# A change to a kernel

A Trainium2 kernel in Tile for eight cores. Each change is traced through the code before it is run; then its result is given, and at the end why.

## The inputs

From the reference program:

~~~python
kernel_name = 'mk_seq_postln_d1_jaxref_r8_e2594e'
~~~

The reference program's inputs, by name, type and shape, before any split over the cores:

~~~text
L0_attn_x: bfloat16 [4, 512, 128]
L0_attn_Wkqv: bfloat16 [16, 128, 264]
L0_attn_bkqv: bfloat16 [16, 264]
L0_attn_Wp: bfloat16 [128, 128]
L0_attn_bp: bfloat16 [128]
L0_ffn_router_ln_scale: bfloat16 [128]
L0_ffn_router_ln_bias: bfloat16 [128]
L0_ffn_router_w: bfloat16 [8, 128]
L0_ffn_router_b: bfloat16 [8]
L0_ffn_expert_ln_scale: bfloat16 [8, 128]
L0_ffn_expert_ln_bias: bfloat16 [8, 128]
L0_ffn_w1: bfloat16 [8, 512, 128]
L0_ffn_b1: bfloat16 [8, 512]
L0_ffn_w2: bfloat16 [8, 128, 512]
L0_ffn_b2: bfloat16 [8, 128]
~~~

## The kernel

This version passes the check below. Lines that stand in the diff are not repeated here, as marked.

~~~python
# ... lines 1 to 5 stand in the diff
I32 = mybir.dt.int32
# ... lines 7 to 12 stand in the diff
NE = 8
HID = 512
# ... lines 15 to 23 stand in the diff
    nc.vector.tensor_scalar(y[:], seed[:], -1.0, float(0x5F3759DF), op0=ALU.mult, op1=ALU.add)
    cur = y[:].bitcast(F32)
    for it in range(iters):
        t = pool.tile([128, n], F32, name=f"rs_t{it}")
        nc.vector.tensor_tensor(t[:], cur, cur, ALU.mult)
        t2 = pool.tile([128, n], F32, name=f"rs_u{it}")
        nc.vector.scalar_tensor_tensor(t2[:], t[:], -0.5, v, op0=ALU.mult, op1=ALU.mult)
        if it == iters - 1:
            dst = out
        else:
            nt = pool.tile([128, n], F32, name=f"rs_n{it}")
            dst = nt[:]
# ... lines 36 to 341 stand in the diff
~~~

## The check

Each version is built for the chip and then run in the instruction-level simulator with its race detector on. The run must end, and the outputs must be finite and agree with the reference within bounds. A version can fail by a data race, a semaphore race, a deadlock, NaN or inf, wrong values, a read of memory that it has not written, or a refusal by the build. The simulator fills memory that was never written with NaN and refuses most reads of bytes that still belong to an earlier tile. Tile gives a tile its slot at its first write; tiles of one tag take their slots in the order in which the code first writes them, while other ready work may be reordered; a deadlock over slots is found when the kernel is built.

## Change 1, to the kernel above

~~~diff
--- before.py
+++ after.py
@@ -1,5 +1,5 @@
 import concourse.bass as bass
-import concourse.tile as tile
+from contextlib import ExitStack
 from concourse import mybir
 BF = mybir.dt.bfloat16
 F32 = mybir.dt.float32
@@ -7,6 +7,7 @@
 U32 = mybir.dt.uint32
 ALU = mybir.AluOpType
 AF = mybir.ActivationFunctionType
+ET = mybir.EngineType
 D = 128
 NH = 16
 DH = 8
@@ -15,9 +16,18 @@
 SCALE = 1.0 / (128.0 ** 0.5)
 E1 = 1e-5
 E2 = 1e-6
+GROUPS = [list(range(8))]
 def input_shard_spec():
-    return {"L0_attn_x": (("core_a", "core_b"), None, None)}
-def rsqrt_newton(nc, pool, out, v, n, iters=3):
+    ex = ("core_a", "core_b", "hbm")
+    return {
+        "L0_attn_x": (("core_a", "core_b"), None, None),
+        "L0_ffn_expert_ln_scale": (ex, None),
+        "L0_ffn_expert_ln_bias": (ex, None),
+        "L0_ffn_w1": (ex, None, None),
+        "L0_ffn_b1": (ex, None),
+        "L0_ffn_w2": (ex, None, None),
+    }
+def rsqrt_newton(nc, pool, out, v, n, iters=2):
     seed = pool.tile([128, n], I32, name="rs_seed")
     nc.vector.tensor_scalar(seed[:], v.bitcast(I32), 1, None, op0=ALU.logical_shift_right)
     y = pool.tile([128, n], I32, name="rs_y")
@@ -36,306 +46,535 @@
         nc.vector.scalar_tensor_tensor(dst, t2[:], 1.5, cur, op0=ALU.add, op1=ALU.mult)
         cur = dst
 def kernel(tc, ins, outs):
-    nc = tc.nc
-    x = ins["L0_attn_x"][0]
-    Wkqv = ins["L0_attn_Wkqv"]
-    out = outs[0]
-    P = ExitPools(tc)
-    with P as pools:
-        cst, wrk, ps_s, ps_q, ps_pv = pools
-        build(tc, nc, ins, x, Wkqv, out, cst, wrk, ps_s, ps_q, ps_pv)
-class ExitPools:
-    def __init__(self, tc):
-        from contextlib import ExitStack
-        self.tc = tc
-        self.st = ExitStack()
-    def __enter__(self):
-        tc, st = self.tc, self.st
-        st.__enter__()
-        cst = st.enter_context(tc.sbuf_pool(name="cst", bufs=1))
-        wrk = st.enter_context(tc.sbuf_pool(name="wrk", bufs=2))
-        ps_s = st.enter_context(tc.psum_pool(name="ps_s", bufs=2))
-        ps_q = st.enter_context(tc.psum_pool(name="ps_q", bufs=3))
-        ps_pv = st.enter_context(tc.psum_pool(name="ps_pv", bufs=1))
-        return cst, wrk, ps_s, ps_q, ps_pv
-    def __exit__(self, *a):
-        return self.st.__exit__(*a)
-def build(tc, nc, ins, x, Wkqv, out, cst, wrk, ps_s, ps_q, ps_pv):
-    rows = cst.tile([64, 128], BF, name="rows")
-    xT = cst.tile([128, 1, 512], BF, name="xT")
-    wkT = cst.tile([128, 2, 2048], BF, name="wkT")
-    w1T = [cst.tile([128, 1, 2048], BF, name=f"w1T{i}") for i in range(2)]
-    w2T = [cst.tile([128, 4, 512], BF, name=f"w2T{i}") for i in range(2)]
-    wv = cst.tile([128, NH, DH], BF, name="wv")
-    wp = cst.tile([128, 128], BF, name="wp")
-    bprow = cst.tile([1, 128], BF, name="bprow")
-    rbrow = cst.tile([1, NE], BF, name="rbrow")
-    b1row = cst.tile([1, NE * HID], BF, name="b1row")
-    b2row = cst.tile([1, NE * D], BF, name="b2row")
-    wflat = Wkqv.rearrange("h d e -> (h d) e")
-    nc.sync.dma_start_transpose(xT[:], x[:, :])
-    for a, b in ((0, 256), (256, 1024), (1024, 2048)):
-        nc.sync.dma_start_transpose(wkT[:, :, a:b], wflat[a:b, 0:256])
-    w1f = ins["L0_ffn_w1"].rearrange("e h d -> (e h) d")
-    w2f = ins["L0_ffn_w2"].rearrange("e d h -> (e d) h")
-    for i in range(2):
-        nc.sync.dma_start_transpose(w1T[i][:], w1f[2048 * i:2048 * (i + 1), :])
-        nc.sync.dma_start_transpose(w2T[i][:], w2f[512 * i:512 * (i + 1), :])
-    g = nc.gpsimd
-    a = nc.scalar
-    a.dma_start(rows[0:16, :], ins["L0_attn_bkqv"][:, 128:256])
-    a.dma_start(wv[:], Wkqv[:, :, 256:264].rearrange("h d e -> d h e"))
-    g.dma_start(rows[16:24, :], ins["L0_ffn_expert_ln_scale"][:, :])
-    g.dma_start(rows[24:32, :], ins["L0_ffn_expert_ln_bias"][:, :])
-    g.dma_start(rows[32:40, :], ins["L0_ffn_router_w"][:, :])
-    g.dma_start(rows[40:41, :], ins["L0_ffn_router_ln_scale"].rearrange("(a d) -> a d", a=1))
-    g.dma_start(rows[41:42, :], ins["L0_ffn_router_ln_bias"].rearrange("(a d) -> a d", a=1))
-    with nc.allow_non_contiguous_dma(reason="bv row"):
-        g.dma_start(rows[42:43, :].rearrange("a (h e) -> a h e", h=NH),
-                    ins["L0_attn_bkqv"][:, 256:264].rearrange("(a h) e -> a h e", a=1))
-    g.dma_start(wp[:], ins["L0_attn_Wp"][:, :])
-    g.dma_start(bprow[:], ins["L0_attn_bp"].rearrange("(a d) -> a d", a=1))
-    g.dma_start(rbrow[:], ins["L0_ffn_router_b"].rearrange("(a d) -> a d", a=1))
-    g.dma_start(b1row[:], ins["L0_ffn_b1"].rearrange("(a e) h -> a (e h)", a=1))
-    g.dma_start(b2row[:], ins["L0_ffn_b2"].rearrange("(a e) h -> a (e h)", a=1))
-    ident = cst.tile([128, 128], BF, name="ident")
-    ident32 = cst.tile([128, 128], F32, name="ident32")
-    zer = cst.tile([128, 128], F32, name="zer")
-    onesrow = cst.tile([1, 128], BF, name="onesrow")
-    onesrow32 = cst.tile([1, 128], F32, name="onesrow32")
-    mboth = cst.tile([128, 2, 64], BF, name="mboth")
-    mneg = cst.tile([128, 2, 64], BF, name="mneg")
-    iota8 = cst.tile([128, NE], F32, name="iota8")
-    vaug = cst.tile([128, 4, NH, 9], BF, name="vaug")
-    nc.gpsimd.memset(zer[:], 0.0)
-    nc.gpsimd.affine_select(ident32[:], zer[:], pattern=[[-1, 128]], compare_op=ALU.not_equal,
-                            fill=1.0, base=0, channel_multiplier=1)
-    nc.vector.tensor_copy(ident[:], ident32[:])
-    nc.gpsimd.affine_select(mboth[:], zer[:].rearrange("p (a b) -> p a b", a=2),
-                            pattern=[[1, 2], [2, 64]], compare_op=ALU.is_ge,
-                            fill=-30000.0, base=0, channel_multiplier=-1)
-    nc.gpsimd.iota(iota8[:], pattern=[[1, NE]], base=0, channel_multiplier=0,
-                   allow_small_or_imprecise_dtypes=True)
-    nc.vector.memset(onesrow[:], 1.0)
-    nc.vector.memset(onesrow32[:], 1.0)
-    nc.gpsimd.memset(vaug[:, :, :, 8:9], 1.0)
-    j = nc.vector.partition_id() % 2
-    nc.vector.tensor_copy(mneg[:], mboth[:, bass.ds(j, 1), :].to_broadcast([128, 2, 64]))
-    cps = ps_q.tile([128, 64], BF, name="cps", tag="q")
-    nc.tensor.transpose(cps[:, 0:43], rows[0:43, :], ident[0:43, 0:43])
-    colb = cst.tile([128, 43], BF, name="colb")
-    nc.vector.tensor_copy(colb[:], cps[:, 0:43])
-    colf = cst.tile([128, 43], F32, name="colf")
-    nc.vector.tensor_copy(colf[:], cps[:, 0:43])
-    bqT = colb[:, 0:16]
-    lsT = colf[:, 16:24]
-    lbT = colf[:, 24:32]
-    rwT = colf[:, 32:40]
-    rsc = colf[:, 40:41]
-    rbc = colf[:, 41:42]
-    rwS = cst.tile([128, NE], F32, name="rwS")
-    nc.vector.tensor_scalar(rwS[:], rwT, rsc, None, op0=ALU.mult)
-    bvb = cst.tile([128, 128], BF, name="bvb")
-    nc.gpsimd.tensor_copy(bvb[:], colb[:, 42:43].to_broadcast([128, 128]))
-    rcp = ps_q.tile([1, NE], F32, name="rcp", tag="q")
-    nc.tensor.matmul(rcp[:], lhsT=rbc, rhs=rwT, start=True, stop=True)
-    rconst = cst.tile([1, NE], F32, name="rconst")
-    nc.vector.tensor_tensor(rconst[:], rcp[:], rbrow[:], ALU.add)
-    xq = cst.tile([128, 256], BF, name="xq")
-    nc.vector.tensor_copy(xq[:], xT[:, 0, :].rearrange("p (i two) -> p i two", two=2)[:, :, bass.ds(j, 1)]
-                          .rearrange("p i o -> p (i o)"))
-    vps = ps_q.tile([128, 4, 128], F32, name="vps", tag="q")
-    for k in range(4):
-        nc.tensor.matmul(vps[:, k, :], lhsT=xT[:, 0, 128 * k:128 * (k + 1)],
-                         rhs=wv[:].rearrange("p h e -> p (h e)"), start=True, stop=True)
-    nc.scalar.copy(vaug[:, :, :, 0:8], vps[:].rearrange("p k (h e) -> p k h e", h=NH))
-    pv = ps_pv.tile([128, 2, NH, 9], F32, name="pv")
-    qT = [None] * 8
-    c_sb = {}
-    def make_q(pr):
-        mp = ps_q.tile([128, 2, 128], F32, name="mp", tag="q")
+    with ExitStack() as st:
+        Kernel(tc, ins, outs, st).run()
+class Kernel:
+    def __init__(self, tc, ins, outs, st):
+        self.tc, self.nc, self.ins, self.out = tc, tc.nc, ins, outs[0]
+        self.cst = st.enter_context(tc.sbuf_pool(name="cst", bufs=1))
+        self.wrk = st.enter_context(tc.sbuf_pool(name="wrk", bufs=2))
+        self.ps_s = st.enter_context(tc.psum_pool(name="ps_s", bufs=2))
+        self.ps_q = st.enter_context(tc.psum_pool(name="ps_q", bufs=3))
+        self.ps_pv = st.enter_context(tc.psum_pool(name="ps_pv", bufs=1))
+    def c(self, shape, dt, name):
+        return self.cst.tile(shape, dt, name=name)
+    def setup(self):
+        nc, c, ins = self.nc, self.c, self.ins
+        g, a, v = nc.gpsimd, nc.scalar, nc.vector
+        wflat = ins["L0_attn_Wkqv"].rearrange("h d e -> (h d) e")
+        self.xn = c([128, 4, 128], BF, "xn")
+        self.wkT = c([128, 2, 2048], BF, "wkT")
+        self.w1T = c([128, 1, HID], BF, "w1T")
+        self.w2T = c([128, 4, 128], BF, "w2T")
+        self.wv = c([128, NH, DH], BF, "wv")
+        self.wp = c([128, 128], BF, "wp")
+        self.rbb = c([128, NE], BF, "rbb")
+        self.rowsA = c([128, 128], BF, "rowsA")
+        self.rowsB = c([128, 128], BF, "rowsB")
+        self.bppad = c([128, 128], BF, "bppad")
+        self.b1pad = c([128, HID], BF, "b1pad")
+        self.b2pad = c([128, D], BF, "b2pad")
+        self.ident = c([128, 128], BF, "ident")
+        self.ident32 = c([128, 128], F32, "ident32")
+        self.zer = c([128, 128], F32, "zer")
+        self.warm = c([128, 128], BF, "warm")
+        self.eps1 = c([128, 1], F32, "eps1")
+        self.e0 = c([128, 128], BF, "e0")
+        self.e0s = c([128, 128], BF, "e0s")
+        self.cmat = c([128, 128], F32, "cmat")
+        self.iota8 = c([128, NE], F32, "iota8")
+        self.c01 = c([1, 2], F32, "c01")
+        self.vaug = c([128, 4, NH, 9], BF, "vaug")
+        self.xT = c([128, 514], BF, "xT")
+        self.gpad = [c([128, 128], BF, f"gpad{i}") for i in range(2)]
+        self.pA = [c([128, 2, 2, 256], BF, f"pA{i}") for i in range(2)]
+        self.pB = [c([128, 2, 512], BF, f"pB{i}") for i in range(3)]
+        v.memset(self.warm[:], 0.0)
+        v.memset(self.rowsA[:], 0.0)
+        v.memset(self.eps1[:], E1)
+        nc.sync.dma_start(self.xn[:], self.ins["L0_attn_x"][0].rearrange("(k p) d -> p k d", p=128))
+        a.dma_start(self.rowsA[0:16, :], ins["L0_attn_bkqv"][:, 128:256])
+        a.dma_start(self.wv[:], ins["L0_attn_Wkqv"][:, :, 256:264].rearrange("h d e -> d h e"))
+        wk = self.wkT
+        for h0, n in ((0, 2), (2, 6), (8, 8)):
+            nc.sync.dma_start_transpose(wk[:, :, 128 * h0:128 * (h0 + n)],
+                                        wflat[128 * h0:128 * (h0 + n), 0:256])
+        nc.sync.dma_start_transpose(self.w1T[:], ins["L0_ffn_w1"][0])
+        nc.sync.dma_start_transpose(self.w2T[:], ins["L0_ffn_w2"][0])
+        g.memset(self.zer[:], 0.0)
+        g.affine_select(self.ident32[:], self.zer[:], pattern=[[-1, 128]], compare_op=ALU.not_equal,
+                        fill=1.0, base=0, channel_multiplier=1)
+        v.tensor_copy(self.ident[:], self.ident32[:])
+        v.memset(self.xT[:], 0.0)
+        v.memset(self.vaug[:, :, :, 8:9], 1.0)
+        v.memset(self.c01[:, 0:1], 0.0)
+        v.memset(self.c01[:, 1:2], 1.0)
+        pid = v.partition_id()
+        self.j = pid % 2
+        self.joff = (7 - pid) % 2
+        v.tensor_copy(self.vaug[0:1, 0, :, 8:9],
+                      self.c01[:, bass.ds(self.j, 1)].rearrange("p (a b) -> p a b", a=1).to_broadcast([1, NH, 1]))
+        tiny = c([1, 2], F32, "tiny")
+        a.activation(tiny[:], self.c01[:], AF.Exp)
+        g.memset(self.b1pad[:], 0.0)
+        for t_ in (self.rowsB, self.bppad, self.b2pad, self.gpad[0], self.gpad[1]):
+            g.memset(t_[:], 0.0)
+        for t_ in self.pB:
+            g.memset(t_[:, :, 0:64], 0.0)
+        for t_ in self.pA:
+            g.memset(t_[:, :, :, 0:64], 0.0)
+        row = lambda n: ins[n].rearrange("(a d) -> a d", a=1)
+        g.dma_start(self.rowsB[0:1, :], ins["L0_ffn_expert_ln_scale"][:, :])
+        g.dma_start(self.rowsB[1:2, :], ins["L0_ffn_expert_ln_bias"][:, :])
+        g.dma_start(self.b1pad[0:1, :], ins["L0_ffn_b1"][:, :])
+        g.dma_start(self.rowsB[2:10, :], ins["L0_ffn_router_w"][:, :])
+        g.dma_start(self.rowsB[10:11, :], row("L0_ffn_router_ln_scale"))
+        g.dma_start(self.rowsB[11:12, :], row("L0_ffn_router_ln_bias"))
+        with nc.allow_non_contiguous_dma(reason="value bias as one row"):
+            g.dma_start(self.rowsB[12:13, :].rearrange("a (h e) -> a h e", h=NH),
+                        ins["L0_attn_bkqv"][:, 256:264].rearrange("(a h) e -> a h e", a=1))
+        sy = nc.sync
+        sy.dma_start(self.wp[:], ins["L0_attn_Wp"][:, :])
+        sy.dma_start(self.bppad[0:1, :], row("L0_attn_bp"))
+        sy.dma_start(self.rbb[:], row("L0_ffn_router_b").to_broadcast([128, NE]))
+        sy.dma_start(self.b2pad[0:NE, :], ins["L0_ffn_b2"][:, :])
+    def prep_x(self):
+        nc = self.nc
+        self.pvbank = self.ps_pv.tile([128, 512], F32, name="pvbank")
+        self.pv = self.pvbank[:, 0:288].rearrange("p (t h c) -> p t h c", t=2, h=NH)
+        self.cs = {h0: self.c([128, n], F32, f"cs{h0}") for h0, n in ((0, 2), (2, 6), (8, 8))}
+        self.cs_of = {}
+        self.busy(20)
+        xps = self.ps_s.tile([128, 4, 128], BF, name="xps", tag="s")
+        for k in range(4):
+            nc.tensor.transpose(xps[:, k, :], self.xn[:, k, :], self.ident[:])
+        nc.vector.tensor_copy(self.xT[:, bass.ds(self.joff, 512)], xps[:].rearrange("p k n -> p (k n)"))
+        rp = self.ps_q.tile([128, 128], BF, name="rpA", tag="q")
+        nc.tensor.transpose(rp[:], self.rowsA[:], self.ident[:])
+        self.bqT = self.c([128, 16], BF, "bqT")
+        nc.scalar.copy(self.bqT[:], rp[:, 0:16])
+    def busy(self, n):
+        for _ in range(n):
+            self.nc.tensor.matmul(self.pvbank[:, 384:512], lhsT=self.warm[:, 0:128], rhs=self.warm[:, 0:128],
+                                  start=True, stop=True, skip_group_check=True)
+    def xq(self, lo, hi):
+        return self.xT[:, 1 + 2 * lo:2 * hi:2]
+    def make_v(self):
+        nc = self.nc
+        vps = self.ps_q.tile([128, 4, 128], F32, name="vps", tag="q")
+        for k in range(4):
+            nc.tensor.matmul(vps[:, k, :], lhsT=self.xT[:, 128 * k:128 * (k + 1)],
+                             rhs=self.wv[:].rearrange("p h e -> p (h e)"), start=True, stop=True)
+        nc.vector.tensor_copy(self.vaug[:, :, :, 0:8], vps[:].rearrange("p k (h e) -> p k h e", h=NH))
+    def make_c(self, h0, n):
+        nc = self.nc
+        cp = self.ps_q.tile([128, 16], F32, name="cp", tag="q")
+        for i in range(n):
+            h = h0 + i
+            nc.tensor.matmul(cp[:, i:i + 1], lhsT=self.wkT[:, 0, 128 * h:128 * h + 128],
+                             rhs=self.bqT[:, h:h + 1], start=True, stop=True)
+        nc.vector.tensor_copy(self.cs[h0][:], cp[:, 0:n])
+        for i in range(n):
+            self.cs_of[h0 + i] = self.cs[h0][:, i:i + 1]
+    def m_mm(self, dst, h):
+        self.nc.tensor.matmul(dst, lhsT=self.wkT[:, 1, 128 * h:128 * h + 128],
+                              rhs=self.wkT[:, 0, 128 * h:128 * h + 128], start=True, stop=True)
+    def first_m(self):
+        nc = self.nc
+        self.m0 = [self.c([128, 128], BF, f"m0_{i}") for i in range(2)]
+        mp = [self.ps_q.tile([128, 128], F32, name=f"mp0{i}", tag="q") for i in range(2)]
         for i in range(2):
-            h = 2 * pr + i
-            nc.tensor.matmul(mp[:, i, :], lhsT=wkT[:, 1, 128 * h:128 * h + 128],
-                             rhs=wkT[:, 0, 128 * h:128 * h + 128], start=True, stop=True)
-        m_sb = wrk.tile([128, 2, 128], BF, name="m_sb")
-        nc.vector.tensor_copy(m_sb[:], mp[:])
-        cp = ps_q.tile([128, 2, 1], F32, name="cp", tag="q")
+            self.m_mm(mp[i][:], i)
+        nc.vector.tensor_copy(self.m0[0][:], mp[0][:])
+        nc.scalar.copy(self.m0[1][:], mp[1][:])
+    def first_q(self):
+        nc = self.nc
+        qp = [self.ps_q.tile([128, 256], F32, name=f"qp0{i}", tag="q") for i in range(2)]
+        q = [self.c([128, 256], BF, f"q0_{i}") for i in range(2)]
         for i in range(2):
-            h = 2 * pr + i
-            nc.tensor.matmul(cp[:, i, :], lhsT=wkT[:, 0, 128 * h:128 * h + 128],
-                             rhs=bqT[:, h:h + 1], start=True, stop=True)
-        cs = wrk.tile([128, 2, 1], F32, name="cs")
-        nc.vector.tensor_copy(cs[:], cp[:])
-        qp = ps_q.tile([128, 2, 256], F32, name="qp", tag="q")
+            nc.tensor.matmul(qp[i][:], lhsT=self.m0[i][:], rhs=self.xq(0, 256), start=True, stop=True)
+        nc.vector.tensor_scalar(q[0][:], qp[0][:], self.cs_of[0], None, op0=ALU.add)
+        nc.scalar.activation(q[1][:], qp[1][:], AF.Identity, bias=self.cs_of[1])
+        self.qT[0] = [q[0][:], q[1][:]]
+    def make_m(self, pr, act=False):
+        nc = self.nc
+        mp = self.ps_q.tile([128, 256], F32, name="mp", tag="q")
         for i in range(2):
-            nc.tensor.matmul(qp[:, i, :], lhsT=m_sb[:, i, :], rhs=xq[:], start=True, stop=True)
-        q = cst.tile([128, 2, 256], BF, name=f"q{pr}")
-        nc.vector.tensor_tensor(q[:], qp[:], cs[:].to_broadcast([128, 2, 256]), ALU.add)
-        qT[pr] = q
-    def mask_mm(sp_cols, stop=True):
-        nc.tensor.matmul(sp_cols, lhsT=ident[:], rhs=mneg[:], start=False, stop=stop)
-    def attn_A(quad):
-        sp = ps_s.tile([128, 2, 512], F32, name="sA", tag="s")
-        for bk in range(2):
-            pr = 2 * quad + bk
+            self.m_mm(mp[:, 128 * i:128 * i + 128], 2 * pr + i)
+        m = self.wrk.tile([128, 256], BF, name="m_sb")
+        if act:
+            nc.scalar.copy(m[:], mp[:])
+        else:
+            nc.vector.tensor_copy(m[:], mp[:])
+        self.m[pr] = m
+    def make_q(self, pr):
+        nc = self.nc
+        m = self.m[pr]
+        qp = self.ps_q.tile([128, 2, 256], F32, name="qp", tag="q")
+        for i in range(2):
+            nc.tensor.matmul(qp[:, i, :], lhsT=m[:, 128 * i:128 * i + 128], rhs=self.xq(0, 256), start=True, stop=True)
+        q = self.c([128, 2, 256], BF, f"q{pr}")
+        h0 = max(h for h in self.cs if h <= 2 * pr)
+        cs = self.cs[h0][:, 2 * pr - h0:2 * pr - h0 + 2].rearrange("p (a b) -> p a b", b=1)
+        nc.vector.tensor_tensor(q[:], qp[:], cs.to_broadcast([128, 2, 256]), ALU.add)
+        self.qT[pr] = [q[:, 0, :], q[:, 1, :]]
+    KB = (3, 2, 0, 1)
+    def scores(self, u):
+        nc = self.nc
+        kind, n = u
+        sp = self.ps_s.tile([128, 2, 512], F32, name="s" + kind, tag="s")
+        self.sp[u] = sp
+        xk = lambda k: self.xT[:, 128 * k:128 * k + 128]
+        if kind == "A":
+            for bk in range(2):
+                q = self.qT[2 * n + bk]
+                for i in range(2):
+                    o = 192 * i
+                    nc.tensor.matmul(sp[:, bk, o:o + 64], lhsT=xk(1), rhs=q[i][:, 64:128], start=True, stop=True)
+                    nc.tensor.matmul(sp[:, bk, o + 64:o + 192], lhsT=xk(0), rhs=q[i][:, 0:128], start=True, stop=True)
+        else:
+            q = self.qT[n]
             for i in range(2):
-                o = 192 * i
-                nc.tensor.matmul(sp[:, bk, o:o + 128], lhsT=xT[:, 0, 0:128], rhs=qT[pr][:, i, 0:128],
-                                 start=(i == 0), stop=False)
-                nc.tensor.matmul(sp[:, bk, o + 128:o + 192], lhsT=xT[:, 0, 128:256], rhs=qT[pr][:, i, 64:128],
-                                 start=False, stop=False)
-                mask_mm(sp[:, bk, o:o + 256].rearrange("p (r c) -> p r c", r=2)[:, :, 0:64], stop=(i == 1))
-        pA = wrk.tile([128, 2, 2, 192], BF, name="pA")
-        nc.scalar.activation(pA[:], sp[:, :, 0:384].rearrange("p b (i c) -> p b i c", i=2), AF.Exp, scale=SCALE)
-        for bk in range(2):
-            for i in range(2):
-                h = 4 * quad + 2 * bk + i
-                nc.tensor.matmul(pv[:, 0, h, :], lhsT=pA[:, bk, i, 0:128], rhs=vaug[:, 0, h, :],
-                                 start=True, stop=False, skip_group_check=True)
-                nc.tensor.matmul(pv[64:128, 0, h, :], lhsT=pA[:, bk, i, 128:192], rhs=vaug[:, 1, h, :],
-                                 start=False, stop=True, skip_group_check=True)
-    def attn_B(pr):
-        sp = ps_s.tile([128, 2, 512], F32, name="sB", tag="s")
-        for i in range(2):
-            for k in range(3):
-                nc.tensor.matmul(sp[:, i, 128 * k:128 * k + 128], lhsT=xT[:, 0, 128 * k:128 * k + 128],
-                                 rhs=qT[pr][:, i, 128:256], start=(k == 0), stop=False)
-            nc.tensor.matmul(sp[:, i, 384:448], lhsT=xT[:, 0, 384:512], rhs=qT[pr][:, i, 192:256],
-                             start=False, stop=False)
-            mask_mm(sp[:, i, 256:512].rearrange("p (r c) -> p r c", r=2)[:, :, 0:64])
-        pB = wrk.tile([128, 2, 448], BF, name="pB")
-        nc.scalar.activation(pB[:], sp[:, :, 0:448], AF.Exp, scale=SCALE)
-        for i in range(2):
-            h = 2 * pr + i
-            for k in range(3):
-                nc.tensor.matmul(pv[:, 1, h, :], lhsT=pB[:, i, 128 * k:128 * k + 128], rhs=vaug[:, k, h, :],
-                                 start=(k == 0), stop=False, skip_group_check=True)
-            nc.tensor.matmul(pv[64:128, 1, h, :], lhsT=pB[:, i, 384:448], rhs=vaug[:, 3, h, :],
-                             start=False, stop=True, skip_group_check=True)
-    def mid(t):
-        st = {}
+                nc.tensor.matmul(sp[:, i, 0:64], lhsT=xk(3), rhs=q[i][:, 192:256], start=True, stop=True)
+                for n_, k in enumerate(self.KB[1:]):
+                    nc.tensor.matmul(sp[:, i, 64 + 128 * n_:192 + 128 * n_], lhsT=xk(k), rhs=q[i][:, 128:256],
+                                     start=True, stop=True)
+    def exps(self, u):
+        nc = self.nc
+        kind, n = u
+        sp = self.sp[u]
+        lst = self.pA if kind == "A" else self.pB
+        p = lst[self.cnt[kind] % len(lst)]
+        self.cnt[kind] += 1
+        self.pt[u] = p
+        if kind == "A":
+            nc.scalar.activation(p[:, :, :, 64:256], sp[:, :, 0:384].rearrange("p b (i c) -> p b i c", i=2),
+                                 AF.Exp, scale=SCALE)
+            d = p[:].rearrange("p b i c -> p (b i) c")[:, :, 64:192]
+            m = 4
+        else:
+            nc.scalar.activation(p[:, :, 64:512], sp[:, :, 0:448], AF.Exp, scale=SCALE)
+            d = p[:, :, 64:192]
+            m = 2
+        d = d.rearrange("p b (a c) -> p b a c", a=2)
+        nc.gpsimd.affine_select(d, d, pattern=[[0, m], [0, 2], [2, 64]], compare_op=ALU.is_ge,
+                                fill=0.0, base=1, channel_multiplier=-1)
+    def pvs(self, u):
+        nc = self.nc
+        kind, n = u
+        p = self.pt[u]
+        for i in range(4 if kind == "A" else 2):
+            if kind == "A":
+                h = 4 * n + i
+                blocks = [(p[:, i // 2, i % 2, 0:128], 1), (p[:, i // 2, i % 2, 128:256], 0)]
+                t = 0
+            else:
+                h = 2 * n + i
+                blocks = [(p[:, i, 128 * n_:128 * n_ + 128], k) for n_, k in enumerate(self.KB)]
+                t = 1
+            for x_, (lhs, k) in enumerate(blocks):
+                nc.tensor.matmul(self.pv[:, t, h, :], lhsT=lhs, rhs=self.vaug[:, k, h, :],
+                                 start=(x_ == 0), stop=(x_ == len(blocks) - 1), skip_group_check=True)
+    def small(self):
+        nc = self.nc
+        g = nc.gpsimd
+        cps = self.ps_q.tile([128, 128], BF, name="cps", tag="q")
+        nc.tensor.transpose(cps[:], self.rowsB[:], self.ident[:])
+        colf = self.c([128, 16], F32, "colf")
+        nc.vector.tensor_copy(colf[:], cps[:, 0:16])
+        lb128 = self.c([128, 1], F32, "lb128")
+        ae = self.c([128, 128], F32, "ae")
+        self.aeh = self.c([128, 128], BF, "aeh")
+        self.ael = self.c([128, 128], BF, "ael")
+        self.rwS = self.c([128, NE], F32, "rwS")
+        self.bvb = self.c([128, 128], BF, "bvb")
+        self.rbcb = self.c([128, 128], F32, "rbcb")
+        self.rwT = colf[:, 2:10]
+        yield
+        g.tensor_scalar(lb128[:], colf[:, 1:2], 1.0 / 128.0, 0.0, op0=ALU.mult, op1=ALU.add)
+        g.tensor_scalar(ae[:], self.cmat[:], colf[:, 0:1], lb128[:], op0=ALU.mult, op1=ALU.add)
+        yield
+        g.tensor_copy(self.aeh[:], ae[:])
+        g.tensor_tensor(self.ael[:], ae[:], self.aeh[:], ALU.subtract)
+        yield
+        g.tensor_scalar(self.rwS[:], self.rwT, colf[:, 10:11], 0.0, op0=ALU.mult, op1=ALU.add)
+        g.tensor_copy(self.bvb[:], colf[:, 12:13].to_broadcast([128, 128]))
+        yield
+        g.tensor_copy(self.rbcb[:], colf[:, 11:12].to_broadcast([128, 128]))
+        yield
+        rcp = self.ps_q.tile([128, NE], F32, name="rcp", tag="q")
+        nc.tensor.matmul(rcp[:], lhsT=self.rbcb[:], rhs=self.rwT, start=True, stop=True)
+        self.rcb = self.c([128, NE], F32, "rcb")
+        nc.vector.tensor_tensor(self.rcb[:], rcp[:], self.rbb[:], ALU.add)
+    def expert(self):
+        nc = self.nc
+        wps = self.ps_q.tile([128, HID], F32, name="wps", tag="q")
+        nc.tensor.matmul(wps[:], lhsT=self.aeh[:], rhs=self.w1T[:, 0, :], start=True, stop=False)
+        nc.tensor.matmul(wps[:], lhsT=self.ael[:], rhs=self.w1T[:, 0, :], start=False, stop=False)
+        nc.tensor.matmul(wps[:], lhsT=self.e0s[:], rhs=self.b1pad[:], start=False, stop=True)
+        self.w1m = self.c([128, HID], BF, "w1m")
+        nc.vector.tensor_copy(self.w1m[:], wps[:])
+    def mid(self, t):
+        nc, wrk = self.nc, self.wrk
+        v, g = nc.vector, nc.gpsimd
+        pv = self.pv
+        yp = self.ps_q.tile([128, 128], F32, name="yp", tag="q")
+        nc.tensor.matmul(yp[:], lhsT=self.xq(128 * t, 128 * t + 128), rhs=self.ident[:], start=True, stop=False)
+        nc.tensor.matmul(yp[:], lhsT=self.e0[:], rhs=self.bppad[:], start=False, stop=False)
+        nc.tensor.matmul(yp[:], lhsT=self.bvb[:], rhs=self.wp[:], start=False, stop=False)
         rc = wrk.tile([128, NH, 1], F32, name="rc")
-        nc.vector.reciprocal(rc[:], pv[:, t, :, 8:9])
+        v.reciprocal(rc[:], pv[:, t, :, 8:9])
         sa = wrk.tile([128, NH, DH], BF, name="sa")
-        nc.vector.tensor_tensor(sa[:], pv[:, t, :, 0:8], rc[:].to_broadcast([128, NH, DH]), ALU.mult)
-        sp = ps_q.tile([128, 128], BF, name="saTp", tag="q")
-        nc.tensor.transpose(sp[:], sa[:].rearrange("p h e -> p (h e)"), ident[:])
+        v.tensor_tensor(sa[:], pv[:, t, :, 0:8], rc[:].to_broadcast([128, NH, DH]), ALU.mult)
+        yield
+        sp = self.ps_q.tile([128, 128], BF, name="saTp", tag="q")
+        nc.tensor.transpose(sp[:], sa[:].rearrange("p h e -> p (h e)"), self.ident[:])
         saT = wrk.tile([128, 128], BF, name="saT")
-        nc.vector.tensor_copy(saT[:], sp[:])
-        yp = ps_q.tile([128, 128], F32, name="yp", tag="q")
-        nc.tensor.matmul(yp[:], lhsT=xq[:, 128 * t:128 * t + 128], rhs=ident[:], start=True, stop=False)
-        nc.tensor.matmul(yp[:], lhsT=onesrow[:], rhs=bprow[:], start=False, stop=False)
-        nc.tensor.matmul(yp[:], lhsT=bvb[:], rhs=wp[:], start=False, stop=False)
-        nc.tensor.matmul(yp[:], lhsT=saT[:], rhs=wp[:], start=False, stop=True)
+        v.tensor_copy(saT[:], sp[:])
+        yield
+        nc.tensor.matmul(yp[:], lhsT=saT[:], rhs=self.wp[:], start=False, stop=True)
         bs = wrk.tile([128, 6], F32, name="bs")
-        nc.vector.bn_stats(bs[:], yp[:])
+        v.bn_stats(bs[:], yp[:])
         mv = wrk.tile([128, 2], F32, name="mv")
-        nc.vector.bn_aggr(mv[:], bs[:])
+        v.bn_aggr(mv[:], bs[:])
         u = wrk.tile([128, 2], F32, name="u")
-        nc.vector.tensor_scalar(u[:, 0:1], mv[:, 1:2], 1.0, E1, op0=ALU.mult, op1=ALU.add)
-        nc.vector.tensor_scalar(u[:, 1:2], mv[:, 1:2], 1.0 + E2, E1 * E2, op0=ALU.mult, op1=ALU.add)
+        v.tensor_scalar(u[:, 0:1], mv[:, 1:2], 1.0, E1, op0=ALU.mult, op1=ALU.add)
+        v.tensor_scalar(u[:, 1:2], mv[:, 1:2], 1.0 + E2, E1 * E2, op0=ALU.mult, op1=ALU.add)
         r = wrk.tile([128, 2], F32, name="r")
         rsqrt_newton(nc, wrk, r[:], u[:], 2)
-        x1 = cst.tile([128, 128], F32, name=f"x1_{t}")
         xh = wrk.tile([128, 128], F32, name="xh")
-        nc.vector.tensor_scalar(xh[:], yp[:], mv[:, 0:1], r[:, 1:2], op0=ALU.subtract, op1=ALU.mult)
-        nc.vector.tensor_scalar(x1[:], yp[:], mv[:, 0:1], r[:, 0:1], op0=ALU.subtract, op1=ALU.mult)
-        xp = ps_q.tile([128, 128], F32, name="xhTp", tag="q")
-        nc.tensor.transpose(xp[:], xh[:], ident32[:])
+        v.tensor_scalar(xh[:], yp[:], mv[:, 0:1], r[:, 1:2], op0=ALU.subtract, op1=ALU.mult)
+        x1 = self.c([128, 128], F32, f"x1_{t}")
+        self.xhb[t] = self.c([128, 128], BF, f"xhb{t}")
+        yield
+        xp = self.ps_q.tile([128, 128], F32, name="xhTp", tag="q")
+        nc.tensor.transpose(xp[:], xh[:], self.ident32[:])
+        v.tensor_scalar(self.xhb[t][:], xp[:], 1.0, None, op0=ALU.add)
         xhT = wrk.tile([128, 128], F32, name="xhT")
-        nc.vector.tensor_copy(xhT[:], xp[:])
-        z = cst.tile([128, NE, 128], BF, name=f"z{t}")
-        for e in range(NE):
-            eng = nc.vector if e in (0, 4) else nc.gpsimd
-            eng.tensor_scalar(z[:, e, :], xhT[:], lsT[:, e:e + 1], lbT[:, e:e + 1], op0=ALU.mult, op1=ALU.add)
-        lp = ps_q.tile([128, NE], F32, name="lp", tag="q")
-        nc.tensor.matmul(lp[:], lhsT=xhT[:], rhs=rwS[:], start=True, stop=False)
-        nc.tensor.matmul(lp[:], lhsT=onesrow32[:], rhs=rconst[:], start=False, stop=True)
+        v.tensor_copy(xhT[:], xp[:])
+        v.tensor_scalar(x1[:], yp[:], mv[:, 0:1], r[:, 0:1], op0=ALU.subtract, op1=ALU.mult)
+        yield
+        lp = self.ps_q.tile([128, NE], F32, name="lp", tag="q")
+        nc.tensor.matmul(lp[:], lhsT=xhT[:], rhs=self.rwS[:], start=True, stop=True)
         lg = wrk.tile([128, NE], F32, name="lg")
-        nc.vector.tensor_copy(lg[:], lp[:])
+        v.tensor_tensor(lg[:], lp[:], self.rcb[:], ALU.add)
         m8 = wrk.tile([128, 8], F32, name="m8")
         i8 = wrk.tile([128, 8], U32, name="i8")
-        nc.vector.max_with_indices(m8[:], i8[:], lg[:])
+        v.max_with_indices(m8[:], i8[:], lg[:])
+        dm = wrk.tile([128, 1], F32, name="dm")
+        v.tensor_tensor(dm[:], m8[:, 0:1], m8[:, 1:2], ALU.subtract)
         i8f = wrk.tile([128, 2], F32, name="i8f")
-        nc.vector.tensor_copy(i8f[:], i8[:, 0:2])
-        dm = wrk.tile([128, 1], F32, name="dm")
-        nc.vector.tensor_tensor(dm[:], m8[:, 0:1], m8[:, 1:2], ALU.subtract)
+        v.tensor_copy(i8f[:], i8[:, 0:2])
+        yield
         th = wrk.tile([128, 1], F32, name="th")
         nc.scalar.activation(th[:], dm[:], AF.Tanh, scale=0.5)
         gg = wrk.tile([128, 2], F32, name="gg")
-        nc.vector.tensor_scalar(gg[:, 0:1], th[:], 0.5, 0.5, op0=ALU.mult, op1=ALU.add)
-        nc.vector.tensor_scalar(gg[:, 1:2], th[:], -0.5, 0.5, op0=ALU.mult, op1=ALU.add)
+        v.tensor_scalar(gg[:, 0:1], th[:], 0.5, 0.5, op0=ALU.mult, op1=ALU.add)
+        v.tensor_scalar(gg[:, 1:2], th[:], -0.5, 0.5, op0=ALU.mult, op1=ALU.add)
         g1 = wrk.tile([128, NE], F32, name="g1")
-        nc.vector.tensor_scalar(g1[:], iota8[:], i8f[:, 0:1], gg[:, 0:1], op0=ALU.is_equal, op1=ALU.mult)
+        v.tensor_scalar(g1[:], self.iota8[:], i8f[:, 0:1], gg[:, 0:1], op0=ALU.is_equal, op1=ALU.mult)
         g2 = wrk.tile([128, NE], F32, name="g2")
-        nc.vector.tensor_scalar(g2[:], iota8[:], i8f[:, 1:2], gg[:, 1:2], op0=ALU.is_equal, op1=ALU.mult)
-        gt = cst.tile([128, NE], F32, name=f"gt{t}")
-        nc.vector.tensor_tensor(gt[:], g1[:], g2[:], ALU.add)
-        return x1, z, gt
-    def ffn(t, x1, z, gt):
-        acc = x1
-        for ep in range(NE // 2):
-            hp = ps_s.tile([128, 2, 512], F32, name="hp", tag="s")
-            for k in range(2):
-                e = 2 * ep + k
-                for c in range(4):
-                    nc.tensor.matmul(hp[:, k, 128 * c:128 * c + 128],
-                                     lhsT=w1T[e // 4][:, 0, 512 * (e % 4) + 128 * c:512 * (e % 4) + 128 * c + 128],
-                                     rhs=z[:, e, :], start=(c == 0), stop=False)
-                for c in range(4):
-                    nc.tensor.matmul(hp[:, k, 128 * c:128 * c + 128],
-                                     lhsT=b1row[:, 512 * e + 128 * c:512 * e + 128 * c + 128],
-                                     rhs=onesrow[:], start=False, stop=(c == 3))
-            hs = wrk.tile([128, 2, 4, 128], BF, name="hs")
-            nc.scalar.activation(hs[:].rearrange("p k c n -> p k (c n)"), hp[:], AF.Gelu)
-            for k in range(2):
-                e = 2 * ep + k
-                yp = ps_q.tile([128, 128], F32, name="ype", tag="q")
-                nc.tensor.matmul(yp[:], lhsT=onesrow[:], rhs=b2row[:, 128 * e:128 * e + 128], start=True, stop=False)
-                for c in range(4):
-                    nc.tensor.matmul(yp[:], lhsT=hs[:, k, c, :], rhs=w2T[e // 4][:, c, 128 * (e % 4):128 * (e % 4) + 128],
-                                     start=False, stop=(c == 3))
-                na = wrk.tile([128, 128], F32, name=f"acc{t}")
-                nc.vector.scalar_tensor_tensor(na[:], yp[:], gt[:, e:e + 1], acc[:], op0=ALU.mult, op1=ALU.add)
-                acc = na
+        v.tensor_scalar(g2[:], self.iota8[:], i8f[:, 1:2], gg[:, 1:2], op0=ALU.is_equal, op1=ALU.mult)
+        gt = self.c([128, NE], F32, f"gt{t}")
+        v.tensor_tensor(gt[:], g1[:], g2[:], ALU.add)
+        self.gt[t] = gt
+        gp = self.gpad[t]
+        g.tensor_copy(gp[:, 0:NE], gt[:])
+        self.acc[t] = x1
+        yield
+        gtp = self.ps_q.tile([128, 128], BF, name="gtp", tag="q")
+        nc.tensor.transpose(gtp[:], gp[:], self.ident[:])
+        gT = wrk.tile([128, 128], BF, name="gT")
+        v.tensor_copy(gT[:], gtp[:])
+        yield
+        bp2 = self.ps_q.tile([128, 128], F32, name="bp2", tag="q")
+        nc.tensor.matmul(bp2[:], lhsT=gT[:], rhs=self.b2pad[:], start=True, stop=True)
+        acc = wrk.tile([128, 128], F32, name=f"acc{t}")
+        v.tensor_tensor(acc[:], bp2[:], self.acc[t][:], ALU.add)
+        self.acc[t] = acc
+    def w1(self, t, ep):
+        nc = self.nc
+        hp = self.ps_s.tile([128, 2, 512], F32, name="hp", tag="s")
+        for k in range(2):
+            e = 2 * ep + k
+            for cc in range(4):
+                nc.tensor.matmul(hp[:, k, 128 * cc:128 * cc + 128], lhsT=self.w1all[:, e, 128 * cc:128 * cc + 128],
+                                 rhs=self.xhb[t][:], start=True, stop=True)
+        self.hp[t, ep] = hp
+    def gelu(self, t, ep):
+        hs = self.wrk.tile([128, 2, 4, 128], BF, name="hs")
+        self.nc.scalar.activation(hs[:].rearrange("p k c n -> p k (c n)"), self.hp[t, ep][:], AF.Gelu)
+        self.hs[t, ep] = hs
+    def w2(self, t, ep):
+        nc = self.nc
+        hs = self.hs[t, ep]
+        yp = self.ps_q.tile([128, 2, 128], F32, name="ype", tag="q")
+        for k in range(2):
+            e = 2 * ep + k
+            for cc in range(4):
+                nc.tensor.matmul(yp[:, k, :], lhsT=hs[:, k, cc, :], rhs=self.w2all[:, e, 128 * cc:128 * cc + 128],
+                                 start=(cc == 0), stop=(cc == 3))
+        self.yp[t, ep] = yp
+    def stt(self, t, ep):
+        yp = self.yp[t, ep]
+        for k in range(2):
+            e = 2 * ep + k
+            na = self.wrk.tile([128, 128], F32, name=f"acc{t}")
+            self.nc.vector.scalar_tensor_tensor(na[:], yp[:, k, :], self.gt[t][:, e:e + 1], self.acc[t][:],
+                                                op0=ALU.mult, op1=ALU.add)
+            self.acc[t] = na
+    def ln_out(self, t):
+        nc, wrk = self.nc, self.wrk
+        v = nc.vector
+        acc = self.acc[t]
         bs = wrk.tile([128, 6], F32, name="bs")
-        nc.vector.bn_stats(bs[:], acc[:])
+        v.bn_stats(bs[:], acc[:])
         mv = wrk.tile([128, 2], F32, name="mv")
-        nc.vector.bn_aggr(mv[:], bs[:])
-        u = wrk.tile([128, 1], F32, name="u2")
-        nc.vector.tensor_scalar(u[:], mv[:, 1:2], E1, None, op0=ALU.add)
+        v.bn_aggr(mv[:], bs[:])
         r = wrk.tile([128, 1], F32, name="r2")
-        rsqrt_newton(nc, wrk, r[:], u[:], 1)
-        mine = cst.tile([128, 128], BF, name=f"mine{t}")
-        nc.vector.tensor_scalar(mine[:], acc[:], mv[:, 0:1], r[:], op0=ALU.subtract, op1=ALU.mult)
-        return mine
-    for pr in range(4):
-        make_q(pr)
-    attn_A(0)
-    attn_B(0)
-    attn_B(1)
-    attn_A(1)
-    make_q(4)
-    make_q(5)
-    attn_B(2)
-    make_q(6)
-    make_q(7)
-    attn_B(3)
-    attn_A(2)
-    attn_A(3)
-    mA = mid(0)
-    for pr in range(4, 8):
-        attn_B(pr)
-    every = [cst.tile([128, 8, 128], BF, name=f"every{t}") for t in range(2)]
-    oA = ffn(0, *mA)
-    mB = mid(1)
-    oB = ffn(1, *mB)
-    mines = [oA, oB]
-    ov = out.rearrange("b (t p j) d -> t p b j d", t=2, j=2)
-    with tc.collective(replica_groups=[list(range(8))], shared_outs=[every[0][:], every[1][:]], sems=2) as cc:
-        for t in range(2):
-            cc.remote_dma_broadcast_einops(every[t][:], mines[t][:], remote_sem=cc.sems[t], repeat="R p f -> S p R f")
-        for t in range(2):
-            cc.wait_inc(cc.sems[t], 16, acquire=[every[t][:]])
-            nc.sync.dma_start(out=ov[t], in_=every[t][:].rearrange("p (b j) d -> p b j d", j=2))
+        if t == 0:
+            u = wrk.tile([128, 1], F32, name="u2")
+            v.tensor_scalar(u[:], mv[:, 1:2], E1, None, op0=ALU.add)
+            rsqrt_newton(nc, wrk, r[:], u[:], 1)
+        else:
+            sd = wrk.tile([128, 1], F32, name="sd")
+            nc.scalar.activation(sd[:], mv[:, 1:2], AF.Sqrt, bias=self.eps1[:])
+            v.reciprocal(r[:], sd[:])
+        self.mine[t] = self.c([128, 128], BF, f"mine{t}")
+        v.tensor_scalar(self.mine[t][:], acc[:], mv[:, 0:1], r[:], op0=ALU.subtract, op1=ALU.mult)
+    def run(self):
+        tc, nc = self.tc, self.nc
+        self.m, self.qT, self.sp, self.pt, self.cnt = {}, {}, {}, {}, {"A": 0, "B": 0}
+        self.xhb, self.gt, self.acc, self.mine = {}, {}, {}, {}
+        self.hp, self.hs, self.yp = {}, {}, {}
+        with tc.manual_schedule(engines={ET.PE, ET.DVE, ET.Activation, ET.Pool, ET.SP}):
+            self.body()
+    def body(self):
+        tc, nc = self.tc, self.nc
+        self.setup()
+        g = nc.gpsimd
+        g.affine_select(self.e0[:], self.zer[:], pattern=[[0, 128]], compare_op=ALU.not_equal,
+                        fill=1.0, base=0, channel_multiplier=1)
+        g.tensor_scalar(self.e0s[:], self.e0[:], 1.0 / 128.0, 0.0, op0=ALU.mult, op1=ALU.add)
+        g.tensor_scalar(self.cmat[:], self.ident32[:], -1.0 / 128.0, 0.0, op0=ALU.add, op1=ALU.add)
+        g.iota(self.iota8[:], pattern=[[1, NE]], base=0, channel_multiplier=0,
+               allow_small_or_imprecise_dtypes=True)
+        self.prep_x()
+        A, B = (lambda n: ("A", n)), (lambda n: ("B", n))
+        units = [B(0), B(1), A(0), B(2), B(3), A(1), B(4), B(5), A(2), A(3), B(6), B(7)]
+        m_at = {0: 3, 1: 4, 2: 5, 3: 6, 4: 7}
+        q_at = {0: 2, 2: 3, 3: 4, 4: 5, 5: 6, 6: 7}
+        sm = self.small()
+        md = None
+        self.busy(2)
+        self.first_m()
+        self.make_c(0, 2)
+        self.busy(3)
+        self.first_q()
+        self.busy(4)
+        self.make_m(1, act=True)
+        self.scores(units[0])
+        self.make_c(2, 6)
+        self.make_m(2)
+        self.make_q(1)
+        self.make_v()
+        self.w1all = self.c([128, NE, HID], BF, "w1all")
+        self.w2all = self.c([128, NE, HID], BF, "w2all")
+        gather = tc.collective(replica_groups=GROUPS, shared_outs=[self.w1all[:], self.w2all[:]], sems=2)
+        cc = None
+        for i, u in enumerate(units):
+            self.exps(u)
+            if i + 1 < len(units):
+                self.scores(units[i + 1])
+            if i in q_at:
+                self.make_q(q_at[i])
+            if i in m_at:
+                self.make_m(m_at[i])
+            if i >= 1:
+                self.pvs(units[i - 1])
+            if i == 1:
+                cc = gather.__enter__()
+            if i == 0:
+                next(sm)
+                next(sm)
+                next(sm)
+            if i == 3:
+                self.make_c(8, 8)
+                self.expert()
+                next(sm, None)
+            if i == 4:
+                cc.remote_dma_broadcast_einops(self.w1all[:], self.w1m[:], remote_sem=cc.sems[0],
+                                               repeat="R p f -> S p R f")
+                next(sm, None)
+            if i == 5:
+                cc.remote_dma_broadcast_einops(self.w2all[:], self.w2T[:].rearrange("p c d -> p (c d)"),
+                                               remote_sem=cc.sems[1], repeat="R p f -> S p R f")
+                next(sm, None)
+            if i == 10:
+                md = self.mid(0)
+                next(md)
+            if i == 11:
+                next(md)
+                next(md)
+        cc.wait_inc(cc.sems[0], 16, acquire=[self.w1all[:]])
+        cc.wait_inc(cc.sems[1], 16, acquire=[self.w2all[:]])
+        gather.__exit__(None, None, None)
+        self.pvs(units[-1])
+        self.busy(14)
+        next(md)
+        m1 = self.mid(1)
+        next(m1)
+        self.w1(0, 0)
+        next(md)
+        next(m1)
+        self.w1(0, 1)
+        self.gelu(0, 0)
+        next(md)
+        next(m1)
+        self.gelu(0, 1)
+        self.w2(0, 0)
+        next(md)
+        next(m1)
+        self.w1(0, 2)
+        next(md, None)
+        next(m1)
+        self.stt(0, 0)
+        self.gelu(0, 2)
+        self.w2(0, 1)
+        next(m1)
+        self.w1(0, 3)
+        self.stt(0, 1)
+        next(m1)
+        self.gelu(0, 3)
+        self.w2(0, 2)
+        self.w1(1, 0)
+        self.stt(0, 2)
+        next(m1, None)
+        self.gelu(1, 0)
+        self.w2(0, 3)
+        self.w1(1, 1)
+        self.stt(0, 3)
+        self.ln_out(0)
+        self.gelu(1, 1)
+        self.w2(1, 0)
+        self.w1(1, 2)
+        self.stt(1, 0)
+        self.gelu(1, 2)
+        self.w2(1, 1)
+        self.w1(1, 3)
+        self.stt(1, 1)
+        self.gelu(1, 3)
+        self.w2(1, 2)
+        self.stt(1, 2)
+        self.w2(1, 3)
+        self.stt(1, 3)
+        self.ln_out(1)
+        every = [self.c([128, 8, 128], BF, f"every{t}") for t in range(2)]
+        ov = self.out.rearrange("b (t p j) d -> t p b j d", t=2, j=2)
+        with tc.collective(replica_groups=GROUPS, shared_outs=[every[0][:], every[1][:]], sems=2) as cc:
+            for t in range(2):
+                cc.remote_dma_broadcast_einops(every[t][:], self.mine[t][:], remote_sem=cc.sems[t],
+                                               repeat="R p f -> S p R f")
+            for t in range(2):
+                cc.wait_inc(cc.sems[t], 16, acquire=[every[t][:]])
+                nc.sync.dma_start(out=ov[t], in_=every[t][:].rearrange("p (b j) d -> p b j d", j=2))
~~~

### Trace

1. The diff, in order.
- Imports: `concourse.tile` goes, `ExitStack` comes; `ET` and `GROUPS` are added.
- Shard spec: the expert tensors, except `L0_ffn_b2`, become one expert per core. `rsqrt_newton`'s default `iters` goes from 3 to 2; its calls pass their own count.
- `Kernel` replaces `build`. Pools: `cst` 1, `wrk` 2, `ps_s` 2, `ps_q` 3, `ps_pv` 1.
- `setup`: new padded tiles, memsets, DMAs, and an `xT` of 514 columns.
- `prep_x`, `make_c`, `first_m`, `first_q`, `make_m`, `make_q`: the query path, with bias tiles `cs[0]`, `cs[2]`, `cs[8]`.
- `scores`, `exps`, `pvs`: the mask moves to an `affine_select` after Exp.
- `small`, `mid`: generators advanced by `next`; `expert` is called directly.
- `w1`, `gelu`, `w2`, `stt`, `ln_out`: the expert path over gathered `w1all`, `w2all`.
- `run`, `body`: a manual schedule over five engines, and two collectives.

2. PSUM space. `ps_s` tiles are [128, 2, 512] F32, two banks each, times 2 bufs gives 4. `ps_q` tiles are at most 512 F32, one bank, times 3 gives 3. `pvbank` takes 1. The total is 8 of 8, so it fits.

3. Does `busy` disturb `pv`? It writes `pvbank[:, 384:512]` with `start=True`, and the Trainium skill's PSUM page says that this clears the written-bits of the whole bank, not its data. Its calls come before the first `pvs`, and once more at `self.busy(14)`, after `self.pvs(units[-1])`. No `pv` group is open at either point. Inside `pvs` each head's blocks run from start to stop before the next head starts, so no partial sum is lost.

4. Shifted `xT`. `joff = (7 - pid) % 2` is 1 for an even core and 0 for an odd one. `xq(0, 256)` is `1:512:2`, 256 columns. On an even core column 1 holds x[0], on an odd core x[1]; both are the core's own rows. On an even core column 0 is the zero from `v.memset(self.xT[:], 0.0)`. Its value row is zero and its denominator entry is set from `c01[j]` = 0, so the padding key adds nothing. The mask keeps `1 + 2c - p >= 0`. For block k=3 with query 192+c the key column is 384+p and the query column is 385+2c, which agrees. The `pA` and `pB` columns 0:64 are zeroed and never overwritten.

5. Score inputs by hand. Units are B0, B1, A0, B2, B3, A1, B4, B5, A2, A3, B6, B7. Trip 0 scores B1, needing q1, made before the loop. Trip 2 scores B2, needing q2 from trip 0. Trip 5 scores B4, needing q4 from trip 3. Trip 8 scores A3, needing q6 from trip 5 and q7 from trip 6. Every query tile is produced in time.

6. `m_sb` has two slots. m1 and m2 are written, then q1 reads m1. Trip 0 reads m2 and writes m3; trip 1 writes m4. Trip 2 reads m3 and then writes m5; trip 3 reads m4 and then writes m6. There are never three alive.

7. Who writes `cs` before each `make_q`? `prep_x` creates all three tiles with `self.cs = {h0: self.c([128, n], F32, f"cs{h0}") ...}`, which writes nothing. The only write is in `make_c`: `nc.vector.tensor_copy(self.cs[h0][:], cp[:, 0:n])`.
- `first_q` uses `cs_of[0]` and `cs_of[1]`, filled by `make_c(0, 2)` before it.
- `make_q(1)` computes `h0 = max(h for h in self.cs if h <= 2 * pr)` = 2, and `make_c(2, 6)` stands before it.
- `make_q(2)` and `make_q(3)` also use `cs[2]`, columns 2:4 and 4:6.
- `make_q(4)`: 2*pr = 8, and key 8 is in the dictionary from `prep_x`, so h0 = 8 and the read is `cs[8][:, 0:2]`.

8. When does `make_q(4)` run? `q_at = {0: 2, 2: 3, 3: 4, ...}` puts it in trip 3. Within a trip the order is exps, scores, `if i in q_at: self.make_q(q_at[i])`, `make_m`, `pvs`, and only then `if i == 3: self.make_c(8, 8)`. So in trip 3 the DVE instruction `nc.vector.tensor_tensor(q[:], qp[:], cs.to_broadcast([128, 2, 256]), ALU.add)` is emitted before the `tensor_copy` that first writes `cs[8]`.

9. Could another write or a reorder rescue that? No other line writes `cs8`. Both instructions are on DVE, and `manual_schedule` lists `ET.DVE`. Dependency tracking follows code order as well, so the later copy can at most be a write after that read, never its producer. The tile's slot comes at its first write, which is after this read. The operand is therefore memory never written: NaN fill if an address exists, or a refusal of a tile with no contents. This happens on every core and every schedule.

10. Remaining places: the `mid` generator. It has seven yields, eight sections. `md` runs section 1 in trip 10, sections 2 and 3 in trip 11, then 4 before `w1(0, 0)`, which reads `xhb[0]` written in section 4. `gt[0]` comes in section 6 and the accumulator in section 8, both before `stt(0, 0)`. `ps_q` peaks at m1's `yp`, `ype` of (0,0) and `gtp`: three slots, with `gtp` released by `gT` before `xhTp`. No cycle over slots appears there.

11. `small` has five yields: three `next` calls in trip 0 reach `ael`, and trips 3, 4, 5 give `bvb`, `rbcb`, `rcb`. `expert()` in trip 3 needs `aeh`, `ael`, `e0s`, `b1pad`, all earlier. In `ps_s`, `w1(0, 2)` follows `gelu(0, 0)`, so a slot is free.

12. Weighing. The single finding is the read of `cs8` in `make_q(4)` ahead of `make_c(8, 8)`. It is certain and comes mid-kernel, before any gathered weight is used. NaN through q4 would be only the consequence, and a builder refusal of a read before the first write is a lesser alternative. The forecast is a failure by a read of never-written memory.

Verdict before the run: it reads memory that it has not written, or goes out of bounds (chance of passing: 4 in 100).

### Result

The version read memory that it had not written, or went out of bounds.

~~~text
concourse.bass_interp.WorkerFailure: Worker process crashed during simulation: 1 (exit code 1), 2 (exit code 1), 3 (exit code 1), 4 (exit code 1), 5 (exit code 1), 6 (exit code 1), 7 (exit code 1), 8 (exit code 1)
Worker 1 raised RuntimeError: Attempt to read data for sbuf tensor cs8_198 (id: 40) accessed memory that's uninitialized
(The other workers' errors are in this exception's `raised`, and on stderr.)
~~~

## Trying a fix

Steps 7 to 9 found this fault: `cs8_198` in the message of Worker 1 is the tile `cs8`, read by `self.make_q(4)` in trip 3 before `self.make_c(8, 8)` writes it. The repair must place that write before the read; the end of trip 2 does so.

~~~diff
--- before.py
+++ after.py
@@ -499,6 +499,7 @@
                 next(sm)
                 next(sm)
+            if i == 2:
+                self.make_c(8, 8)
             if i == 3:
-                self.make_c(8, 8)
                 self.expert()
                 next(sm, None)
~~~

At the end of trip 2 `cs8` gets all eight columns, and `make_q(4)` to `make_q(7)` read it only from trip 3 on. `wkT` and `bqT` are requested earlier. The `cp` tile takes one of three `ps_q` slots and its copy frees it before the next `qp`, so no slot cycle appears and the PSUM total stays at 8 banks. The first fault may still hide one in the gathers or the tail. Chance of passing: 83 in 100.

The patched version passed the check.

The run confirms that writing `cs8` at the end of trip 2 removes the refused read, and that no second fault shows in the gathers or the tail; the patched version was not run on a chip. The patch cures the fault. It gives up only the later place of those eight small matmuls and their copy, which now stand before trip 3's scores instead of after its `pvs`.

## Why change 1 failed

The rule that decides is the check's: no read of memory that the version has not written. Before the change, `make_q` made its own bias tile and filled it with `nc.vector.tensor_copy(cs[:], cp[:])` ahead of the add in the same call, so no caller could put the read first. The change split the filling off into `make_c` and left the order to the loop.

On a chip (not run) the add would take whatever bytes lay in that slot as the query bias of heads 8 and 9, so those heads' attention would be computed from a false bias; the checker is not merely objecting.

The trace in hindsight. The forecast was right. Steps 7 and 8 decided it, and both hold.

Step 9 left open whether the read meets NaN or a refusal; the message settles it as a refusal of uninitialized memory. Its remark on the slot rests on the rule stated with the check; that the read stays ahead of the copy is borne out by the message and by the repair.

Steps 10 and 11 found no second fault on the generators or the PSUM slots, and the patched version, which differs only in the moved call, agrees by passing. Step 3's view of `busy` on the `pvbank` bank is likewise not contradicted there.

To carry over. When tiles are created in a table ahead of time and filled by separate calls in a hand-ordered loop, check for each lookup that the filling call, and not just the table key, comes earlier: before the loop, in an earlier trip, or ahead of the lookup in the same trip.
